# A change to a kernel

A Trainium2 kernel in raw Bass. Each change is traced through the code before it is run; then its result is given, and at the end why.

## The inputs

From the reference program:

~~~python
kernel_name = 'mk_gnn_ffn_d2_gnn_r16_6b0e25'
~~~

The reference program's inputs, by name, type and shape:

~~~text
x: float32 [1250, 768]
src: int32 [40000]
dst: int32 [40000]
L0_gnn_W1s: float32 [768, 768]
L0_gnn_b1s: float32 [768]
L0_gnn_W1d: float32 [768, 768]
L0_gnn_b1d: float32 [768]
L0_gnn_attn1: float32 [8, 96]
L0_gnn_ln1_w: float32 [768]
L0_gnn_ln1_b: float32 [768]
L0_gnn_Wos: float32 [768, 768]
L0_gnn_bos: float32 [768]
L0_gnn_Wod: float32 [768, 768]
L0_gnn_bod: float32 [768]
L0_gnn_attno: float32 [1, 768]
L0_gnn_lno_w: float32 [768]
L0_gnn_lno_b: float32 [768]
L0_ffn_phi: float32 [768, 32, 32]
L0_ffn_scale: float32 [1]
L0_ffn_w1: float32 [32, 768, 192]
L0_ffn_b1: float32 [32, 192]
L0_ffn_w2: float32 [32, 192, 768]
L0_ffn_b2: float32 [32, 768]
L1_gnn_W1: float32 [768, 768]
L1_gnn_b1: float32 [768]
L1_gnn_W2: float32 [768, 768]
L1_gnn_b2: float32 [768]
L1_ffn_router_w: float32 [768, 8]
L1_ffn_router_b: float32 [8]
L1_ffn_w1: float32 [8, 768, 1152]
L1_ffn_b1: float32 [8, 1152]
L1_ffn_w2: float32 [8, 1152, 768]
L1_ffn_b2: float32 [8, 768]
~~~

## The kernel

This version passes the check below. Parts that the changes do not touch are left out, as marked.

~~~python
from contextlib import ExitStack
import concourse.bass as bass
from concourse import mybir
ALU = mybir.AluOpType
ACT = mybir.ActivationFunctionType
AX = mybir.AxisListType
F32 = mybir.dt.float32
I32 = mybir.dt.int32
U32 = mybir.dt.uint32
FR = mybir.dt.float32r
F16, BF16 = mybir.dt.float16, mybir.dt.bfloat16
U16 = mybir.dt.uint16
P = 128
NODES, D = 1250, 768
# ... lines 15 to 18 left out
EDGES = 40000
WIDE, NARROW = 4, P // 4
# ... lines 21 to 24 left out
TILES = WIDE_GROUPS * WIDE
# ... lines 26 to 28 left out
NEAR_VISITS = -(-EDGES // P) + NEAR_BLOCKS - 1
# ... lines 30 to 32 left out
NEAR_LIST = VN * VQ
assert VQ <= P
PAIR_VISITS = -(-EDGES // (2 * P)) + NB - 1
PAIR_RING = 8
# ... lines 37 to 41 left out
HEADS = 8
BANK = 512
ds = bass.ds
def bcast(ap, axis, n):
    new = ap.unsqueeze(axis)
    shape = list(new.shape)
    shape[axis] = n
    return new.broadcast_to(shape)
class Chain:
    def __init__(self, eng, sem):
        self.eng, self.sem, self.base, self.i, self.per, self.n = eng, sem, 0, None, 0, 0
# ... lines 53 to 62 left out
        at = self.base + self.n
        self.eng.wait_ge(self.sem, at if self.i is None else self.i * self.per + at)
        return ins
class Scope(ExitStack):
# ... lines 67 to 74 left out
    def sb(self, name, shape, dt=F32):
        return self.enter_context(self.nc.sbuf_tensor(f"{self.name}_{name}", shape, dt))
    def ps(self, name, shape):
        return self.enter_context(self.nc.psum_tensor(f"{self.name}_{name}", shape, F32))
    def sem(self, name):
        self.sems.append(self.nc.alloc_semaphore(f"{self.name}_{name}"))
        return self.sems[-1]
def head_width(heads):
    he = D // heads + 3
# ... lines 84 to 96 left out
        last = nc.vector.bn_aggr(W.mv[:, b, :], st[:, b])
# ... lines 98 to 111 left out
        to, at = H[:, b, :], X[:, b, 0:D]
        if dealt:
            to, at = to.rearrange("p (k q) -> p k q", k=KD), at.rearrange("p (q k) -> p k q", k=KD)
        last = nc.vector.tensor_scalar(to, at, W.mv[:, b, 0:1], W.rstd[:, b:b + 1], ALU.subtract, ALU.mult)
# ... lines 116 to 126 left out
def inverse_roots(nc, dve, chain, W, val, root, out):
    W.n += 1
    dve.sem_inc(W.s_val, 1)
# ... lines 130 to 139 left out
def setup(nc, R, x, src, dst):
    EARLY = 3
    LISTS = ((1, 6, NEAR_LIST), (2, 7, PAIR_VISITS), (WIDE, 5, WIDE_VISITS))
    with Scope(nc, "set") as c:
        rows = c.sb("rows", [TQ, 2, 4, P], I32)
# ... lines 145 to 151 left out
        before = [c.sb(f"before{n}", [TQ, 4, visits], BF16) for n, (_, _, visits) in enumerate(LISTS)]
# ... lines 153 to 173 left out
        s_before, s_units, s_hot, s_lists, s_local = (c.sem(n) for n in ("before", "units", "hot", "listed", "local"))
# ... lines 175 to 208 left out
        def _(dve):
# ... lines 210 to 271 left out
            dve.sem_inc(s_local, 1)
# ... lines 273 to 330 left out
GATHERED = 8
# ... lines 332 to 345 left out
def project(nc, R, name, weights, table, biases, attn, heads):
    hd, he = D // heads, head_width(heads)
    width = heads * he
    with Scope(nc, name) as c:
        w = [c.sb("w0", [P, KD, D]), R.X[:, 0:KD, :]]
        bias = [c.sb(f"bias{j}", [P, D]) for j in range(2)]
        spare = R.L[:].rearrange("p h n -> p (h n)")
        at, rows, dest = (spare[:, n * D:(n + 1) * D] for n in range(3))
# ... lines 354 to 356 left out
        psT = [c.ps(f"psT{s}", [P, 2, BANK]) for s in range(2)]
        psO = [c.ps(f"psO{j}", [P, 2, BANK]) for j in range(2)]
        s_w, s_b, s_v = [c.sem(f"weights{j}") for j in range(2)], c.sem("biases"), c.sem("v")
        s_rows, s_turn, s_turned, s_mm, s_taken, s_out, s_store = (c.sem(x) for x in ("rows", "turn", "turned", "mm", "taken", "out", "store"))
# ... lines 361 to 364 left out
        def _(sp):
            for j in range(2):
                for k in range(KD):
                    sp.dma_start(w[j][:, k, :], weights[j][k * P:(k + 1) * P, :]).then_inc(s_w[j], 16)
                if j == 0:
# ... lines 370 to 372 left out
                    sp.wait_ge(s_w[0], 16 * KD)
            for s in range(2):
                sp.dma_start(R.dsts[:, s, :], R.near_rows[s * 4:s * 4 + 4, :].rearrange("k p -> (k p)").partition_broadcast(P)).then_inc(R.s_dsts[s], 16)
            for b in range(NB):
# ... lines 377 to 384 left out
                sp.sem_inc(s_free, 1)
            sp.wait_ge(s_store, 16 * (1 + NB))
        @block.scalar
        def _(act):
            act.sem_inc(s_store, 16)
            act.sem_inc(s_free, 1)
            act.sem_inc(s_turn, 1)
            act.sem_inc(s_turned, 2)
            with act.Fori(0, NB // 2) as i:
                for s in range(2):
                    b = i * 2 + s
                    act.wait_ge(s_turn, b + 1)
                    nc.scalar.copy(rows, blk(R.H, b)).then_inc(s_rows, 1)
                    act.wait_ge(s_turn, b + 2)
                    act.wait_ge(s_mm, b * 4 + 4)
                    nc.scalar.copy(rowsT[s][:].rearrange("p (a k) q -> p a (k q)", a=2), psT[s][:, :, 0:HALF]).then_inc(s_turned, 1)
# ... lines 401 to 408 left out
        def _(dve):
            chain = Chain(dve, s_v)
            dve.sem_inc(s_mm, 8)
            dve.sem_inc(s_taken, 4)
# ... lines 413 to 417 left out
            if he > hd + 3:
                nc.vector.memset(outs[:, :, hd + 3:he], 0.0)
            for r in (high_, low_):
                cols = byhead(r[:].bitcast(F32))
                nc.vector.memset(cols[:, :, hd:he], 0.0)
# ... lines 423 to 427 left out
            if he > hd + 3:
                nc.vector.memset(scaled[:, :, hd + 3:he], 0.0)
# ... lines 430 to 435 left out
            with dve.Fori(0, NB) as b:
# ... lines 437 to 441 left out
                for a in range(2):
# ... lines 443 to 445 left out
                    p, q = (t.rearrange("p (h e) -> p h e", h=hh) for t in (psO[0][:, a, 0:HALF], bias[0][:, cut]))
# ... lines 447 to 450 left out
                for a in range(2):
                    cut, some = slice(a * HALF, (a + 1) * HALF), slice(a * hh, (a + 1) * hh)
                    dve.wait_ge(s_mm, b * 4 + a + 11)
                    nc.vector.tensor_tensor(dest[:, cut], psO[1][:, a, 0:HALF], bias[1][:, cut], ALU.add).then_inc(s_taken, 1)
# ... lines 455 to 464 left out
        def _(pe):
# ... lines 466 to 471 left out
            def multiply(b, s):
                pe.wait_ge(s_turned, b + 3)
                for j in range(2):
                    pe.wait_ge(s_w[j], 16 * KD)
                    for a in range(2):
                        pe.wait_ge(s_taken, b * 4 + j * 2 + a + 1)
                        for k in range(KD):
                            last = nc.tensor.matmul(psO[j][:, a, 0:HALF], rowsT[s][:, k, :], w[j][:, k, a * HALF:(a + 1) * HALF],
# ... lines 480 to 490 left out
def logits_copied(nc, R, name, fs, heads, begun):
    hd, he = D // heads, head_width(heads)
    width = heads * he
    half = width // 2
    RING = GATHERED
    PAIRS = BATCHES // 2
    with Scope(nc, name) as c:
        at, away, one, spread = R.at, R.away, R.one, R.spread
        g, s_g = gathered(R, width), R.s_near
        dsts, s_d = R.dsts, R.s_dsts
        zr = c.sb("zr", [P, 4, width])
        psZ = [c.ps(f"psZ{k}", [P, 2, BANK]) for k in range(4)]
# ... lines 503 to 506 left out
        def _(sp):
            def load(t, s):
                sp.wait_ge(s_away, t + 1)
                sp.dma_start(dsts[:, s, :], R.near_rows[0:NEAR_VISITS].rearrange("(t k) p -> t (k p)", k=4)[ds(t, 1), :].squeeze(0).partition_broadcast(P)).then_inc(s_d[s], 16)
# ... lines 511 to 515 left out
        def _(act):
            act.sem_inc(s_spread, 3)
            act.sem_inc(s_away, 3)
            act.sem_inc(s_mm, 8)
# ... lines 520 to 527 left out
            def copy(n, j, i):
                act.wait_ge(s_g[j], i * 16 + 16)
                act.wait_ge(s_part, n + 1)
                nc.scalar.copy(psZ[j % 4][:, 1, 0:half], g[:, j, half:width]).then_inc(s_copied, 1)
            act.wait_ge(s_begun, 1)
            with act.Fori(0, PAIRS) as i:
                for s in range(2):
                    t = i * 2 + s + 1
                    copy(i * 8 + s * 4, s * 4, i)
                    distances(t, 1 - s, i + s)
                    copy(i * 8 + s * 4 + 1, s * 4 + 1, i)
                    copy(i * 8 + s * 4 + 2, s * 4 + 2, i)
                    one_hots(t, 1 - s)
                    copy(i * 8 + s * 4 + 3, s * 4 + 3, i)
            for j in range(4):
                copy(BATCHES * 4 - 4 + j, j, PAIRS)
        @block.gpsimd
        def _(pool):
            first_gathers(nc, R, fs, width, begun, RING)
            for n in range(RING, NEAR_VISITS):
                pool.wait_ge(s_mm, n - RING + 9)
                nc.gpsimd.indirect_dma_start(
                    out=g[:, n % RING, :], out_offset=None, in_=fs,
                    in_offset=bass.IndirectOffsetOnAxis(ap=R.near_src[:, n:n + 1], axis=0)).then_inc(s_g[n % RING], 16)
        @block.vector
        def _(dve):
            chain = Chain(dve, s_v)
            dve.sem_inc(s_part, 4)
            chain(nc.vector.memset(R.L[:, :, NEAR_VISITS:NEAR_LIST], 0.0))
            def reduce(n, j):
                k = j % 4
                dve.wait_ge(s_mm, n + 9)
                if heads > 1:
                    for h in range(heads):
                        lo, hi = h * he, (h + 1) * he
                        last = nc.vector.scalar_tensor_tensor(out=zr[:, k, lo:hi], in0=psZ[k][:, lo // half, lo % half:lo % half + he], scalar=0.0, in1=at[:, lo:hi],
                                                              op0=ALU.max, op1=ALU.mult, accum_out=R.L[:, h, ds(n, 1)])
                else:
                    last = nc.vector.scalar_tensor_tensor(out=zr[:, k, :].rearrange("p (a e) -> p a e", a=2), in0=psZ[k][:, :, 0:half], scalar=0.0,
                                                          in1=at[:].rearrange("p (a e) -> p a e", a=2), op0=ALU.max, op1=ALU.mult, accum_out=R.L[:, 0, ds(n, 1)])
# ... lines 568 to 575 left out
        def _(pe):
            def visit(n, j, t):
                k = j % 4
                b = pe.value_load(R.near_block[0:1, ds(n, 1)], min_val=0, max_val=NEAR_BLOCKS - 1)
                if k == 0:
                    pe.wait_ge(s_spread, t + 3)
                pe.wait_ge(s_copied, n + 1)
                rows = R.fd[:, ds(b, 1), :].squeeze(1)
                nc.tensor.matmul(psZ[k][:, 0, 0:half], spread[:, j // 4, k, :], rows[:, 0:half], start=True, stop=True)
                nc.tensor.matmul(psZ[k][:, 1, 0:half], spread[:, j // 4, k, :], rows[:, half:width], start=False, stop=True, skip_group_check=True)
                nc.tensor.matmul(psZ[k][:, 0, 0:half], R.ident[:], g[:, j, 0:half], start=False, stop=True, skip_group_check=True).then_inc(s_mm, 1)
# ... lines 587 to 589 left out
            with pe.Fori(0, PAIRS) as i:
                for j in range(8):
                    visit(i * 8 + j, j, i * 2 + j // 4)
            for j in range(4):
                visit(BATCHES * 4 - 4 + j, j, BATCHES - 1)
def edge_softmax(nc, R, name, heads, summed, table=None, width=0):
    W = P + 2
    with Scope(nc, name) as c:
        S = c.sb("S", [VQ, VN, heads, W])
# ... lines 599 to 606 left out
        banks = c.ps("banks", [P, 8, BANK])
# ... lines 608 to 625 left out
        def _(pe):
            for q in range(VN):
                for h in range(heads):
                    n = q * heads + h
                    t = nc.tensor.transpose(banks[0:VQ, n // 4, n % 4 * P:(n % 4 + 1) * P], R.L[:, h, q * VQ:(q + 1) * VQ], R.ident[:])
# ... lines 631 to 642 left out
            for q in range(VN):
# ... lines 644 to 646 left out
                else:
                    lo, hi = (0, 2 * PAIR_VISITS) if q == 0 else (max(0, q * VQ - NEAR_BLOCKS), min(2 * PAIR_VISITS, q * VQ + VQ + 2 * NB))
# ... lines 649 to 654 left out
        def _(act):
            act.wait_ge(s_same, 1)
            for q in range(VN):
                nc.scalar.copy(pen[:, 1, q, :, 1:P], bcast(same[:, q], 1, heads)).then_inc(s_pen, 1)
            if summed:
                for b in range(NB):
                    nc.scalar.activation(R.sums[:, b].rearrange("p (c i) -> p c i", c=NB), bcast(R.ident[:], 1, NB), ACT.Copy, scale=0.0).then_inc(s_empty, 1)
# ... lines 662 to 664 left out
            for h in range(heads):
                act.wait_ge(s_ret, h + 1)
                cols = TILES if summed else NEAR_VISITS
                nc.scalar.copy(R.L[:, h, 0:cols], banks[:, h, 0:cols]).then_inc(s_retd, 1)
        @block.gpsimd
        def _(pool):
# ... lines 671 to 675 left out
            else:
# ... lines 677 to 679 left out
                for n in range(PAIR_RING):
# ... lines 681 to 684 left out
        def _(dve):
# ... lines 686 to 701 left out
            dve.sem_inc(s_same, 1)
            for q in range(VN):
                nc.vector.tensor_copy(pen[:, 0, q, :, 2:P + 1], bcast(same[:, q], 1, heads))
# ... lines 705 to 708 left out
            for q in range(VN):
                nc.vector.tensor_copy(sides[:, q, 2, :], R.ends[:, 0, q, 1:2].broadcast_to([VQ, heads]))
                nc.vector.tensor_copy(sides[:, q, 3, :], R.ends[:, 0, q, P:P + 1].broadcast_to([VQ, heads]))
# ... lines 712 to 715 left out
            for n in range(max(1, VN * heads // 4)):
                dve.wait_ge(s_turn, n + 1)
                to = S[:, n * 4 // heads, n * 4 % heads:n * 4 % heads + 4, 1:P + 1] if heads > 1 else S[:, :, 0, 1:P + 1]
                less = bcast(lost[:, n * 4 // heads, :], 1, 4) if heads > 1 else lost[:]
# ... lines 720 to 723 left out
            for q in it:
                next(it)
                nc.vector.tensor_copy(sides[:, q, 0, :], run[:, 0, :, P:P + 1].squeeze(2))
                chain(nc.vector.tensor_copy(sides[:, q, 1, :], run[:, 1, :, 1:2].squeeze(2)))
            dve.sem_inc(s_side, 1)
# ... lines 729 to 735 left out
            nc.vector.tensor_tensor(whole, dfirst, dlast, ALU.is_equal)
            nc.vector.tensor_tensor(cont[:, 0:T1], dfirst[:, 1:NEAR_LIST], dlast[:, 0:T1], ALU.is_equal)
            chain(nc.vector.memset(cont[:, T1:NEAR_LIST], 0.0))
            chain(nc.vector.tensor_scalar(nocont[:, 0:T1], cont[:, 0:T1], -NEG, NEG, ALU.mult, ALU.add))
            nc.vector.tensor_tensor(a[:, 3, 1:NEAR_LIST], whole[:, 1:NEAR_LIST], cont[:, 0:T1], ALU.mult)
            nc.vector.tensor_tensor(a[:, 4, 0:NEAR_LIST], whole, cont, ALU.mult)
            chain(nc.vector.memset(a[:, 3, 0:1], 0.0))
            chain(nc.vector.tensor_scalar(a[:, 3:5, :], a[:, 3:5, :], -NEG, NEG, ALU.mult, ALU.add))
            nc.vector.tensor_tensor_scan(seen[:, 0, :], a[:, 3, :], last, NEG, ALU.add, ALU.max)
            chain(nc.vector.tensor_tensor_scan(seen[:, 1, ::-1], a[:, 4, ::-1], first[:, ::-1], NEG, ALU.add, ALU.max))
            nc.vector.memset(carry[:, 0, 0:1], NEG)
            chain(nc.vector.memset(carry[:, 1, T1:NEAR_LIST], NEG))
            nc.vector.tensor_tensor(carry[:, 0, 1:NEAR_LIST], seen[:, 0, 0:T1], a[:, 2, 0:T1], ALU.add)
            chain(nc.vector.tensor_tensor(carry[:, 1, 0:T1], seen[:, 1, 1:NEAR_LIST], a[:, 2, 0:T1], ALU.add))
            dve.sem_inc(s_carry, 1)
            dve.wait_ge(s_back, 1)
            back = psC[0:VQ, 0:2 * VN * heads].rearrange("p (j q h) -> p j q h", j=2, q=VN)
            nc.vector.tensor_copy(S[:, :, :, 0:1], back[:, 0].unsqueeze(3))
            chain(nc.vector.tensor_copy(S[:, :, :, P + 1:W], back[:, 1].unsqueeze(3)))
            it = scans()
            for q in it:
                next(it)
                w = S[:, q, :, 1:P + 1]
                chain(nc.vector.scalar_tensor_tensor(out=w, in0=run[:, 1, :, 1:P + 1], scalar=NEG / 8, in1=w, op0=ALU.max, op1=ALU.subtract))
                dve.sem_inc(s_exp, 1)
def aggregate(nc, R, name, table, width, heads):
# ... lines 762 to 774 stand in the diff
        block = c.enter_context(nc.Block())
        @block.gpsimd
        def _(pool):
            nc.gpsimd.memset(R.acc[:, OWN:NB], 0.0).then_inc(s_cleared, 1)
            for n in range(RING, 2 * PAIR_VISITS):
                pool.wait_ge(s_mm, n - RING + 1 + 8)
                nc.gpsimd.indirect_dma_start(
                    out=g[:, n % RING, 0:width], out_offset=None, in_=table,
                    in_offset=bass.IndirectOffsetOnAxis(ap=R.pair_src[:, n:n + 1], axis=0)).then_inc(s_g[n % RING], 16)
        @block.vector
        def _(dve):
# ... lines 786 to 845 stand in the diff
    BATCH = NB // 2
    fetches, by_scalar = (2, 1, 2, 2), (1, 1, 1, 0)
    SCALAR = sum(by_scalar)
    with Scope(nc, name) as c:
        nodes, one = c.sb("nodes", [P, ROWS], F16), c.sb("one", [P, 1])
        srcf, minus = c.sb("src", [P, TILES]), c.sb("minus", [P, TILES])
        weight = c.sb("weight", [P, TILES, 2], F16)
        away = c.sb("away", [P, ROWS], F16)
        pick = [c.sb(f"pick{j}", [P, WIDE - fetches[j], ROWS], F16) for j in range(DEEP)]
        fetched = [nc.alloc_sbuf_tensor_at(f"{name}_fetched{j}", [P, fetches[j], ROWS], F16, offset=room + sum(fetches[0:j]) * ROWS * 2) for j in range(DEEP - 1)]
        fetched.append(c.sb(f"fetched{DEEP - 1}", [P, fetches[DEEP - 1], ROWS], F16))
        sel = c.sb("sel", [P, DEEP, WIDE, 3, NARROW], F16)
        psC = [c.ps(f"psC{j}", [P, 2, BANK]) for j in range(DEEP)]
        s_v, s_nodes, s_cast, s_minus, s_away, s_eq, s_sel, s_pick, s_mm = (
            c.sem(n) for n in ("v", "nodes", "cast", "minus", "away", "eq", "sel", "pick", "mm"))
        s_part, s_add, s_rows, s_x = c.sem("part"), c.sem("add"), c.sem("rows"), c.sem("x")
        s_fetched = [c.sem(f"fetched{f}") for f in range(DEEP)]
        block = c.enter_context(nc.Block())
        def group_of(eng, v):
            return eng.value_load(R.wide_group[0:1, ds(v, 1)], min_val=0, max_val=WIDE_GROUPS - 1)
        @block.sync
        def _(sp):
            sp.dma_start(rows, table.rearrange("(b p) d -> p b d", p=P)).then_inc(s_rows, 16)
            sp.dma_start(R.X[:, 0:LENT, :], x[0:LENT * P, :].rearrange("(b p) d -> p b d", p=P)).then_inc(s_x, 16)
            sp.wait_ge(s_rows, 16)
            sp.wait_ge(s_x, 16)
# ... lines 872 to 882 left out
        def _(act):
# ... lines 884 to 886 left out
            def make(i, j):
                v, n = i * DEEP + j, i * SCALAR + j
                grp = group_of(act, v)
                act.wait_ge(s_pick, n + 1)
                nc.scalar.activation(away[:], nodes[:], ACT.Abs, bias=minus[:, ds(grp * WIDE, 1)]).then_inc(s_away, 1)
                act.wait_ge(s_mm, v + 1)
                act.wait_ge(s_away, n + 1)
                nc.scalar.activation(pick[j][:, 0, :], away[:], ACT.Relu, scale=-1.0, bias=one[:]).then_inc(s_pick, 1)
            act.sem_inc(s_pick, 1)
            with act.Fori(0, WIDE_VISITS // DEEP) as i:
                for j in range(SCALAR):
                    make(i, j)
            for j in range(min(SCALAR, WIDE_VISITS % DEEP)):
                make(WIDE_VISITS // DEEP, j)
        @block.vector
        def _(dve):
# ... lines 903 to 906 left out
            dve.sem_inc(s_cast, 1)
            w = R.L[:, 0, 0:TILES]
# ... lines 909 to 911 left out
            dve.sem_inc(s_mm, DEEP)
            dve.sem_inc(s_add, DEEP)
            groups, blocks = ([dve.alloc_register(f"{name}_{what}{j}") for j in range(DEEP)] for what in ("group", "block"))
            def place(v, j):
                dve.reg_load(groups[j], R.wide_group[0:1, ds(v, 1)])
                dve.reg_mov(blocks[j], v - dve.snap(groups[j]))
            def make(v, j):
                grp = dve.snap(groups[j], min_val=0, max_val=WIDE_GROUPS - 1)
                own_block = dve.snap(blocks[j], min_val=0, max_val=WIDE_BLOCKS - 1)
                dve.wait_ge(s_mm, v + 1)
                own = sel[:, j, :, 2, :]
                nc.vector.tensor_tensor(own, bcast(nodes[:, ds(own_block * NARROW, NARROW)], 1, WIDE), bcast(R.dst[:, ds(grp * WIDE, WIDE)], 2, NARROW), ALU.is_equal).then_inc(s_eq, 1)
                for k in range(by_scalar[j], WIDE - fetches[j]):
                    nc.vector.tensor_scalar(pick[j][:, k, :], nodes[:], srcf[:, ds(grp * WIDE + k, 1)], None, ALU.is_equal)
                dve.wait_ge(s_eq, v + 1)
                nc.vector.tensor_tensor(sel[:, j, :, 0:2, :], bcast(own, 2, 2), bcast(weight[:, ds(grp * WIDE, WIDE), :], 3, NARROW), ALU.mult).then_inc(s_sel, 1)
            def add(v, j):
                own_block = dve.snap(blocks[j], min_val=0, max_val=WIDE_BLOCKS - 1)
                sums, counts = (t[:, :, ds(own_block * NARROW, NARROW)].rearrange("p (a b) q -> p a b q", a=2) for t in (R.sums, R.counts))
                high, low, edges = (psC[j][:, :, 0:BATCH * 3 * NARROW].rearrange("p a (b k q) -> p a b k q", b=BATCH, k=3)[:, :, :, k, :] for k in range(3))
                dve.wait_ge(s_mm, v + 1 + DEEP)
                dve.wait_ge(s_add, v + DEEP)
                nc.vector.tensor_tensor(sums, sums, low, ALU.add).then_inc(s_part, 1)
                nc.vector.tensor_tensor(counts, counts, edges, ALU.add)
                dve.wait_ge(s_part, v + 1)
                nc.vector.tensor_tensor(sums, sums, high, ALU.add).then_inc(s_add, 1)
            AHEAD = DEEP - 1
            STEPS = WIDE_VISITS - AHEAD
            def step(v, j):
# ... lines 941 to 943 left out
                make(v + AHEAD, ahead)
            for j in range(AHEAD):
                place(j, j)
                make(j, j)
# ... lines 948 to 954 left out
            dve.wait_ge(s_add, WIDE_VISITS + DEEP)
        @block.tensor
        def _(pe):
            def multiply(i, j):
                v, n = i * DEEP + j, fetches[j]
                pe.wait_ge(s_add, v + 1)
# ... lines 961 to 964 left out
                for b in range(NB):
                    to = psC[j][:, b // BATCH, b % BATCH * 3 * NARROW:(b % BATCH + 1) * 3 * NARROW]
                    for k in range(WIDE):
                        own = pick[j][:, k, b * P:(b + 1) * P] if k < WIDE - n else fetched[j][:, k - WIDE + n, b * P:(b + 1) * P]
                        last = nc.tensor.matmul(to, own, sel[:, j, k].rearrange("p k q -> p (k q)"), start=(k == 0), stop=(k == WIDE - 1))
# ... lines 970 to 975 left out
def finish_project(nc, R, name, heads, acc, weight, bias, weights, table, biases, attn):
    hd, he = D // heads, head_width(heads)
    width = head_width(1)
    AHEAD = 2
    with Scope(nc, name) as c:
        W = Roots(c)
        spare = R.L[:].rearrange("p h n -> p (h n)")
# ... lines 983 to 987 left out
        plus, at = [R.X[:, KD + j, :] for j in range(2)], R.X[:, KD + 2, :]
# ... lines 989 to 991 left out
        psT = [c.ps(f"psT{s}", [P, 2, BANK]) for s in range(2)]
        psO = [c.ps(f"psO{j}", [P, 2, BANK]) for j in range(2)]
        s_ln, s_w, s_b, s_v = c.sem("norm"), [c.sem(f"weights{j}") for j in range(2)], c.sem("biases"), c.sem("v")
# ... lines 995 to 1000 left out
        def _(sp):
            sp.dma_start(wt, weight.partition_broadcast(P)).then_inc(s_ln, 16)
            sp.dma_start(bs[:], bias.partition_broadcast(P)).then_inc(s_ln, 16)
            for j in range(2):
                for k in range(KD):
                    sp.dma_start(w[j][:, k, :], weights[j][k * P:(k + 1) * P, :]).then_inc(s_w[j], 16)
# ... lines 1007 to 1012 left out
            for b in range(NB):
# ... lines 1014 to 1021 left out
                sp.sem_inc(s_free, 1)
            sp.wait_ge(s_store, 16 * NB)
        @block.scalar
        def _(act):
# ... lines 1026 to 1035 left out
            def turned(b):
# ... lines 1037 to 1039 left out
                nc.scalar.copy(rowsT[b % 2][:].rearrange("p (a k) q -> p a (k q)", a=2), psT[b % 2][:, :, 0:HALF]).then_inc(s_turned, 1)
# ... lines 1041 to 1061 left out
        def _(dve):
# ... lines 1063 to 1066 left out
            for r in (high, low):
                cols = r[:].bitcast(F32)
                nc.vector.memset(cols[:, D:width], 0.0)
            nc.vector.memset(R.one[:], 1.0).then_inc(s_one, 1)
            degree, inverse = c_degree[:], R.dinv[:]
            chain(nc.vector.tensor_scalar(degree, acc[:, :, heads * he:heads * he + 1].squeeze(2), 1.0, None, ALU.add))
            by_head = acc[:, :, 0:heads * he].rearrange("p b (h e) -> p b h e", h=heads)
            chain(nc.vector.tensor_scalar(den[:], by_head[:, :, :, hd:hd + 1], 1e-30, None, ALU.max))
            chain(nc.vector.reciprocal(den[:], den[:]))
            def divide(b):
                nc.vector.tensor_tensor(v[b % 2][:].rearrange("p (h e) -> p h e", h=heads), by_head[:, b, :, 0:hd], den[:, b].broadcast_to([P, heads, hd]), ALU.mult).then_inc(s_low, 1)
            def normalise(b):
# ... lines 1079 to 1081 left out
                dve.sem_inc(s_done, 1)
# ... lines 1083 to 1088 left out
                dve.sem_inc(s_val, 1)
# ... lines 1090 to 1102 left out
            def project(b):
# ... lines 1104 to 1108 left out
                for a in range(2):
                    cut = slice(a * HALF, (a + 1) * HALF)
                    dve.wait_ge(s_mm, b * 4 + a + 1)
                    nc.vector.tensor_tensor(out[:, cut], psO[0][:, a, 0:HALF], plus[0][:, cut], ALU.add).then_inc(s_taken, 1)
# ... lines 1113 to 1115 left out
                for a in range(2):
                    cut = slice(a * HALF, (a + 1) * HALF)
                    dve.wait_ge(s_mm, b * 4 + a + 3)
                    nc.vector.tensor_tensor(dest[:, cut], psO[1][:, a, 0:HALF], plus[1][:, cut], ALU.add).then_inc(s_taken, 1)
# ... lines 1120 to 1153 left out
        def _(pe):
# ... lines 1155 to 1161 left out
            def multiply(b, j):
                pe.wait_ge(s_turned, b + 1)
                if b == 0:
                    pe.wait_ge(s_w[j], 16 * KD)
                for a in range(2):
                    if b:
                        pe.wait_ge(s_taken, (b - 1) * 4 + j * 2 + a + 1)
                    for k in range(KD):
                        last = nc.tensor.matmul(psO[j][:, a, 0:HALF], rowsT[b % 2][:, k, :], w[j][:, k, a * HALF:(a + 1) * HALF], start=(k == 0), stop=(k == KD - 1))
# ... lines 1171 to 1181 left out
def mix_soft(nc, R, name, rows, store, phi, weight, bias, scale, disp, comb, normed, ph, squares, sums):
    LAG = 5
    MIXED = ((0, HALF), (HALF, D + 4))
    with Scope(nc, name) as c:
# ... lines 1186 to 1193 left out
        psM = [c.ps(f"psM{s}", [P, 2, BANK]) for s in range(2)]
        psT = c.ps("psT", [P, 2, BANK])
        psL = c.ps("psL", [P, 2, BANK])
# ... lines 1197 to 1201 left out
        s_rows, s_turn, s_turned, s_mm, s_sub, s_exp = (c.sem(x) for x in ("rows", "turn", "turned", "mm", "sub", "exp"))
# ... lines 1203 to 1221 left out
        def _(act):
# ... lines 1223 to 1241 left out
            def turned(b):
# ... lines 1243 to 1245 left out
                nc.scalar.copy(rowsT[b % 2][:].rearrange("p (a k) q -> p a (k q)", a=2), turned_of[b][:, :, 0:HALF]).then_inc(s_turned, 1)
# ... lines 1247 to 1275 left out
        def _(dve):
# ... lines 1277 to 1288 left out
            def divisors(b):
# ... lines 1290 to 1294 left out
                dve.sem_inc(s_den, 1)
            def finish(b):
# ... lines 1297 to 1303 left out
                dve.sem_inc(s_val, 1)
# ... lines 1305 to 1311 left out
                dve.sem_inc(s_used, 1)
# ... lines 1313 to 1316 left out
                dve.sem_inc(s_val, 1)
# ... lines 1318 to 1321 left out
            def scale_phi():
# ... lines 1323 to 1325 left out
                dve.sem_inc(s_nval, 1)
# ... lines 1327 to 1331 left out
            def subtract_maxima(b):
# ... lines 1333 to 1338 left out
                nc.vector.tensor_tensor(disp[b].rearrange("p (e s) -> p e s", e=EXPERTS), lg, gm[:, q].broadcast_to([P, EXPERTS, SLOTS]), ALU.subtract).then_inc(s_sub, 1)
# ... lines 1340 to 1419 left out
def soft_slots(nc, R, name, normed, disp, slotsT, hidden_weights):
    with Scope(nc, name) as c:
        ps = [c.ps(f"ps{j}", [P, BANK]) for j in range(4)]
        s_mm, s_copy = c.sem("mm"), c.sem("copy")
# ... lines 1424 to 1439 left out
        def _(act):
            for n in range(2 * KD):
                act.wait_ge(s_mm, n + 1)
                nc.scalar.copy(slotsT[:, n // 2, n % 2 * BANK:(n % 2 + 1) * BANK], ps[n % 4][:]).then_inc(s_copy, 1)
def soft_experts(nc, R, name, hidden_weights, b1, w2, b2, slotsT, eo, room, h, comb, spare):
    G, SHARED = EXPERTS // 4, P // 2
    with Scope(nc, name) as c:
# ... lines 1447 to 1490 left out
        def _(dve):
# ... lines 1492 to 1497 left out
            for half in range(2):
                lo, hi, at = half * EXPERTS, (half + 1) * EXPERTS, half * (EXPERTS + EXPERTS // 2)
                nc.vector.tensor_copy(belongs[lo:hi].rearrange("p (e s) -> p e s", s=SLOTS), bcast(R.ident[lo:hi, at:at + EXPERTS // 2], 2, SLOTS)).then_inc(s_belongs, 1)
# ... lines 1501 to 1567 left out
def soft_combine(nc, R, name, comb, eo, sums, st, stored):
    EARLY = slice(0, NB - 1)
    with Scope(nc, name) as c:
        psO = [c.ps(f"psO{s}", [P, 2, BANK]) for s in range(2)]
        val, root, sq = (c.sb(x, [P, NB]) for x in ("val", "root", "sq"))
        s_mm, s_add, s_stats, s_v, s_val, s_root, s_high = (c.sem(x) for x in ("mm", "add", "stats", "v", "val", "root", "high"))
# ... lines 1574 to 1584 left out
        def _(dve):
            chain = Chain(dve, s_v)
            def add(b):
                dve.wait_ge(s_mm, b + 1)
                x = R.X[:, b, :].rearrange("p (a d) -> p a d", a=2)
                nc.vector.scalar_tensor_tensor(out=x, in0=psO[b % 2][:, :, 0:HALF], scalar=sums[:, b:b + 1], in1=x, op0=ALU.mult, op1=ALU.add).then_inc(s_add, 1)
                dve.wait_ge(s_add, b + 2)
                for a in range(2):
                    last = nc.vector.bn_stats(st[:, b, a, :], R.X[:, b, a * HALF:(a + 1) * HALF])
                last.then_inc(s_stats, 1)
            nc.vector.reciprocal(sums[:], sums[:]).then_inc(s_add, 1)
            dve.wait_ge(s_add, 1)
# ... lines 1597 to 1603 left out
            dve.sem_inc(s_val, 1)
# ... lines 1605 to 1613 left out
        def _(pe):
            for b in range(NB):
                if b >= 2:
                    pe.wait_ge(s_add, b)
# ... lines 1618 to 1621 left out
def gcn_layers(nc, R, name, layers):
# ... lines 1623 to 1626 left out
    with Scope(nc, name) as c:
# ... lines 1628 to 1639 left out
        psO = c.ps("psO", [P, 2, BANK])
# ... lines 1641 to 1645 left out
        s_w, s_b, s_x = c.sem("weights"), c.sem("bias"), c.sem("x")
        s_variance, s_rooted, s_normed = c.sem("variance"), c.sem("rooted"), c.sem("normed")
        last_val, last_root, last_sq = place[:, 0:1], total[:, 0:1], upto[:, 0:1]
        s_last, s_last_root, s_row = c.sem("last"), c.sem("last_root"), c.sem("row")
        block = c.enter_context(nc.Block())
        @block.sync
        def _(sp):
            for n, (weight, b) in enumerate(layers):
# ... lines 1654 to 1658 left out
                sp.dma_start(w, weight.rearrange("(k p) d -> p k d", p=P)).then_inc(s_w, 16)
# ... lines 1660 to 1668 left out
        def _(act):
# ... lines 1670 to 1677 left out
            for n in range(2):
                if n:
                    act.wait_ge(s_mix, 3 * KD)
                    for b in range(NB):
                        act.wait_ge(s_out, b * 2 + 2)
                        nc.scalar.copy(R.high[:, b, :], out[:, b, :]).then_inc(s_high, 1)
                for g, (rows, a) in enumerate(((R.high, 0), (R.high, 1), (R.low, 0), (R.low, 1))):
                    act.wait_ge(s_took, 3 + n * 4 + g + 1)
                    nc.scalar.copy(rows[STRIP, NB - 1, a * HALF:(a + 1) * HALF], psO[0:32, a, 0:HALF]).then_inc(s_copied_rows, 1)
                for m, (lo, hi) in enumerate(CHUNKS):
# ... lines 1688 to 1691 left out
                    for k in range(KD):
                        act.wait_ge(s_mix, (n * 3 + m) * KD + k + 1)
                        nc.scalar.copy(sumT[:, k, 0:(hi - lo) * P], psY[k][:, 0:(hi - lo) * P]).then_inc(s_turned, 1)
# ... lines 1695 to 1697 left out
        def _(dve):
# ... lines 1699 to 1717 left out
            def inverse_deviations(g):
# ... lines 1719 to 1723 left out
                dve.sem_inc(s_variance, 1)
# ... lines 1725 to 1752 left out
            dve.sem_inc(s_many, 1)
# ... lines 1754 to 1766 left out
            dve.sem_inc(s_take, 1)
# ... lines 1768 to 1801 left out
        def _(pe):
# ... lines 1803 to 1819 left out
            def rank():
# ... lines 1821 to 1823 left out
                nc.tensor.matmul(psO[:, 1, 0:NB], ones, many[:], start=True, stop=True).then_inc(s_rank, 1)
# ... lines 1825 to 1872 left out
            for n in range(2):
                first_mixes(n)
                pe.wait_ge(s_w, 16 * (n + 1))
# ... lines 1876 to 1888 left out
class ExpertWeights:
# ... lines 1890 to 1898 left out
        rows = self.w1[ds(e, 1)].squeeze(0).rearrange("(k p) h -> p k h", p=P)[:, q * n:(q + 1) * n, :]
# ... lines 1900 to 1902 left out
        rows = self.w2[ds(e, 1)].squeeze(0).rearrange("(k p) d -> p k d", p=P)[:, q * n:(q + 1) * n, :]
        sp.dma_start(self.second[s][:, q * n:(q + 1) * n, :], rows, **how).then_inc(self.s_second[s][q], 16)
    def load_bias(self, sp, s, e, **how):
        sp.dma_start(self.bias[s * SIDE:(s + 1) * SIDE, :], self.b1[ds(e, 1)].squeeze(0).partition_broadcast(SIDE), **how).then_inc(self.s_bias, 16)
def route(nc, R, name, wr, br, rows_table, out, weights):
    with Scope(nc, name) as c:
        w, bias = c.sb("w", [P, KD, ME]), c.sb("bias", [ME, 1])
        restT, lg = c.sb("restT", [P, KD, ROWS - 2 * BANK]), c.sb("lg", [ME, ROWS])
        cols = [weights.first[1][:, :, 0:BANK], weights.first[1][:, :, BANK:2 * BANK], restT[:]]
# ... lines 1912 to 1936 left out
        s_w, s_v, s_c, s_turn, s_turned, s_mm = (c.sem(x) for x in ("weights", "v", "consts", "turn", "turned", "mm"))
# ... lines 1938 to 1942 left out
        def _(sp):
            sp.dma_start(w[:], wr.rearrange("(k p) e -> p k e", p=P)).then_inc(s_w, 16)
            sp.dma_start(bias[:], br.rearrange("(e o) -> e o", o=1)).then_inc(s_w, 16)
# ... lines 1946 to 1973 left out
        def _(dve):
# ... lines 1975 to 1979 left out
            def logit(g):
                lo, hi = g * BANK, min((g + 1) * BANK, ROWS)
                dve.wait_ge(s_mm, g + 1)
                if g == 0:
                    dve.wait_ge(s_w, 32)
# ... lines 1985 to 1995 left out
            dve.sem_inc(s_sub, 1)
# ... lines 1997 to 2015 left out
            dve.sem_inc(s_member, 1)
# ... lines 2017 to 2038 left out
            dve.sem_inc(s_listed, 1)
# ... lines 2040 to 2063 left out
            for n in range(0, PAIRED, PAIRED // 4):
                part = slice(n, n + PAIRED // 4)
                nc.vector.tensor_tensor(in_row[:, part], bcast(R.nodes[:, 0:P], 1, PAIRED // 4), bcast(row_of[:, part], 2, P), ALU.is_equal).then_inc(s_hot, 1)
# ... lines 2067 to 2073 left out
        def _(pe):
# ... lines 2075 to 2080 left out
            def multiply(g):
                lo, hi = g * BANK, min((g + 1) * BANK, ROWS)
                pe.wait_ge(s_turned, hi // P)
                if g == 0:
                    pe.wait_ge(s_w, 32)
# ... lines 2086 to 2114 left out
def experts(nc, R, name, rows_table, weights, b2, out):
    THIRD = MHID // PARTS
    with Scope(nc, name) as c:
        w1t, w2t, s_w1, s_w2 = weights.first, weights.second, weights.s_first, weights.s_second
        b1t, s_b1 = weights.bias, weights.s_bias
        rows = [R.H[:, s, :] for s in range(2)]
# ... lines 2121 to 2127 left out
        s_turn, s_turned, s_h, s_sum, s_gelu, s_cross, s_crossed, s_y, s_add = (
# ... lines 2129 to 2134 left out
        def _(sp):
# ... lines 2136 to 2139 left out
            def load_outer_bias(s, e, **how):
                sp.dma_start(b2t[sides[s], :], b2[ds(e, 1)].squeeze(0).partition_broadcast(SIDE), **how).then_inc(s_b2, 16)
# ... lines 2142 to 2156 left out
            def outer(i, n):
# ... lines 2158 to 2163 left out
                sp.wait_ge(s_add, i + 1)
# ... lines 2165 to 2172 left out
        def _(pool):
# ... lines 2174 to 2181 left out
            for i in range(MP):
                pool.wait_ge(s_scaled, i + 1)
                if i:
                    pool.wait_ge(s_put, 32 * i)
                    pool.sem_inc(s_landed, 1)
# ... lines 2187 to 2195 left out
        def _(act):
            for i in range(MP):
# ... lines 2198 to 2201 left out
                for q in range(PARTS):
                    act.wait_ge(s_cross, i * PARTS + q + 1)
                    n = KH // PARTS
                    nc.scalar.copy(hT[:, q * n:(q + 1) * n, :].rearrange("p k q -> p (k q)"), psT[:, q, 0:n * P]).then_inc(s_crossed, 1)
        @block.vector
        def _(dve):
# ... lines 2208 to 2218 left out
            def finish(i):
# ... lines 2220 to 2223 left out
                nc.vector.tensor_tensor(y[i % 2].rearrange("p (a d) -> p a d", a=2), psY[:, :, 0:HALF], b2t.rearrange("p (a d) -> p a d", a=2), ALU.add).then_inc(s_add, 1)
                dve.wait_ge(s_add, i + 1)
# ... lines 2226 to 2235 left out
        def _(pe):
# ... lines 2237 to 2264 left out
            def outer(i):
                pe.wait_ge(s_crossed, (i + 1) * PARTS)
                if i:
                    pe.wait_ge(s_add, i)
# ... lines 2269 to 2287 left out
def program(nc, A, out):
    with ExitStack() as ctx:
        def sb(name, shape, dt=F32):
            return ctx.enter_context(nc.sbuf_tensor(name, shape, dt))
        class R:
            pass
        R.ident = sb("ident", [P, P])
        R.nodes = sb("nodes", [P, P])
        R.X = sb("X", [P, NB, D])
        h_at = -(-nc.sbuf_base // 32) * 32
        R.H = sb("H", [P, NB, D])
        sb("wider", [P, 8 * NB])
        R.dinv = sb("dinv", [P, NB])
        R.st = sb("st", [P, NB, 2, 6])
        R.mv, R.rstd = sb("mv", [P, NB, 2]), sb("rstd", [P, NB])
        R.eye = nc.dram_tensor("eye", (ROWS, ROWS), F16, kind="Internal").ap()
        stored = nc.dram_tensor("stored", (P, NB, ROWS), U16, kind="Internal").ap()
        R.near_rows = nc.dram_tensor("near_rows", (NEAR_LIST, P), BF16, kind="Internal").ap()
        def table(name, width, rows=ROWS):
# ... lines 2307 to 2314 left out
        with ExitStack() as gat:
            def keep(name, shape, dt=F32):
                return gat.enter_context(nc.sbuf_tensor(name, shape, dt))
# ... lines 2318 to 2332 left out
            R.L = gat.enter_context(nc.sbuf_tensor("L", [P, HEADS, NEAR_LIST], F32))
            apart_sems = gat.enter_context(Scope(nc, "gt"))
            s_dsts = [[apart_sems.sem(f"dsts{n}{s}") for s in range(2)] for n in range(2)]
            R.s_fetched = [apart_sems.sem(f"fetched{j}") for j in range(PAIR_RING)]
# ... lines 2337 to 2339 left out
            for n, heads, ws, wd, bs, bd, at, lw, lb in layers:
# ... lines 2341 to 2344 left out
                if n == 1:
                    R.s_dsts, R.s_near = s_dsts[0], s_nears[0]
                    with nc.sbuf_tensor("fd1", [P, NEAR_BLOCKS, width], FR) as R.fd, nc.sbuf_tensor("dsts1", [P, 2, 4 * P], BF16) as R.dsts, spreading(1, width):
# ... lines 2348 to 2353 left out
                with nc.sbuf_tensor("fd2", [P, NEAR_BLOCKS * width + 16], FR) as fd:
                    R.fd = fd[:, 0:NEAR_BLOCKS * width].rearrange("p (n e) -> p n e", e=width)
                    before, cols, many, lw, lb = first
# ... lines 2357 to 2367 left out
            rows = nc.alloc_sbuf_tensor_at("rows", [P, NB, width], F32, offset=h_at)
# ... lines 2369 to 2396 left out
        with ExitStack() as gcn:
            R.room = gcn.enter_context(nc.sbuf_tensor("room", [P, NB * ROWS], F32, side="right"))
            R.excess = nc.alloc_sbuf_tensor_at("excess", [P, NB, ROWS], BF16, offset=counts_at)
            gcn.enter_context(nc.sbuf_tensor("high_room", [P, (high_at - nc.sbuf_base) // 4 + NB * D], F32))
            R.low = nc.alloc_sbuf_tensor_at("low", [P, NB, D], FR, offset=h_at)
            gcn_layers(nc, R, "gc", ((A["L1_gnn_W1"], A["L1_gnn_b1"]), (A["L1_gnn_W2"], A["L1_gnn_b2"])))
        R.slots = sb("slots", [P, MP, 4], I32)
        R.block_expert = sb("block_expert", [1, MB], I32)
        R.block_fresh = sb("block_fresh", [1, MB], I32)
        rows_table = table("moe_rows", D)
        with Scope(nc, "ew") as c:
            weights = ExpertWeights(c, A["L1_ffn_w1"], A["L1_ffn_w2"], A["L1_ffn_b1"])
# ... lines 2409 to 2429 left out
~~~

## The check

Each version is built for the chip and then run in the instruction-level simulator with its race detector on. The run must end, and the outputs must be finite and agree with the reference within bounds. A version can fail by a data race, a semaphore race, a deadlock, NaN or inf, wrong values, a read of memory that it has not written, or a refusal by the build. The simulator fills memory that was never written with NaN and refuses most reads of bytes that still belong to an earlier tile.

## Change 1, to the kernel above

~~~diff
--- before.py
+++ after.py
@@ -762,13 +762,16 @@
     cols = width + 1
     cuts = [(0, width // 2), (width // 2, cols)]
     he = width // heads
-    RING, DEEP, OWN = PAIR_RING, 4, 3
-    LOOPS = PAIR_VISITS // DEEP
-    TAIL = PAIR_VISITS - LOOPS * DEEP
+    RING, DEEP, BANKS, OWN = PAIR_RING, 4, 3, 3
+    STEP = DEEP * BANKS
+    LOOPS = PAIR_VISITS // STEP
+    TAIL = PAIR_VISITS - LOOPS * STEP
     with Scope(nc, name) as c:
         g, s_g = R.fetched, R.s_fetched
         sel = c.sb("sel", [P, DEEP, 2, P], FR)
-        psO = [c.ps(f"psO{s}", [P, 2, BANK]) for s in range(DEEP)]
+        psO = [c.ps(f"psO{s}", [P, 2, BANK]) for s in range(BANKS)]
+        weights = [c.ps(f"weights{s}", [P, BANK])[:, 0:heads] for s in range(2)]
+        s_weights = c.sem("weights")
         s_v, s_cleared = c.sem("v"), c.sem("cleared")
         s_w = [c.sem(f"w{k}") for k in range(2)]
         s_mm, s_sel, s_add = c.sem("mm"), c.sem("sel"), c.sem("add")
@@ -786,60 +789,71 @@
             chain = Chain(dve, s_v)
             chain(nc.vector.memset(g[:, :, width:cols], 1.0))
             dve.sem_inc(s_mm, 8)
-            dve.sem_inc(s_add, 8)
-            def make(v, j, i):
+            dve.sem_inc(s_add, 2 * BANKS)
+            dve.sem_inc(s_w[0], 2)
+            def make(v, u, i):
+                j = u % DEEP
                 dve.wait_ge(s_mm, v * 2 + 2)
                 nc.vector.tensor_tensor(sel[:, j], bcast(R.nodes[:, 0:P], 1, 2), bcast(R.pair_dst[:, ds(v * 2, 2)], 2, P), ALU.is_equal).then_inc(s_sel, 1)
                 rows = g[:, j * 2, 0:width].rearrange("p (h e) -> p h e", h=heads)
-                dve.wait_ge(s_g[j * 2], i * 16 + 16)
-                nc.vector.tensor_tensor(rows, rows, R.L[:, :, ds(v * 2, 1)].broadcast_to([P, heads, he]), ALU.mult).then_inc(s_w[0], 1)
+                dve.wait_ge(s_g[j * 2], (i * BANKS + u // DEEP) * 16 + 16)
+                dve.wait_ge(s_weights, v + 1)
+                nc.vector.tensor_tensor(rows, rows, bcast(weights[u % 2], 2, he), ALU.mult).then_inc(s_w[0], 1)
             def add(v, j):
                 b = dve.value_load(R.pair_block[0:1, ds(v, 1)], min_val=0, max_val=NB - 1)
-                dve.wait_ge(s_add, v * 2 + 8)
+                dve.wait_ge(s_add, v * 2 + 2 * BANKS)
                 dve.wait_ge(s_mm, v * 2 + 10)
                 for a, (lo, hi) in enumerate(cuts):
                     acc = R.acc[:, ds(b, 1), lo:hi].squeeze(1)
-                    nc.vector.tensor_tensor(acc, acc, psO[j][:, a, 0:hi - lo], ALU.add).then_inc(s_add, 1)
+                    nc.vector.tensor_tensor(acc, acc, psO[j % BANKS][:, a, 0:hi - lo], ALU.add).then_inc(s_add, 1)
             make(0, 0, 0)
             chain(nc.vector.memset(R.acc[:, 0:OWN], 0.0))
             dve.wait_ge(s_cleared, 1)
             with dve.Fori(0, LOOPS) as i:
-                for j in range(DEEP):
-                    make(i * DEEP + j + 1, (j + 1) % DEEP, i + (j + 1) // DEEP)
-                    add(i * DEEP + j, j)
+                for j in range(STEP):
+                    make(i * STEP + j + 1, (j + 1) % STEP, i + (j + 1) // STEP)
+                    add(i * STEP + j, j)
             for j in range(TAIL):
                 if j + 1 < TAIL:
-                    make(LOOPS * DEEP + j + 1, j + 1, LOOPS)
-                add(LOOPS * DEEP + j, j)
-            dve.wait_ge(s_add, PAIR_VISITS * 2 + 8)
+                    make(LOOPS * STEP + j + 1, j + 1, LOOPS)
+                add(LOOPS * STEP + j, j)
+            dve.wait_ge(s_add, (PAIR_VISITS + BANKS) * 2)
         @block.scalar
         def _(act):
-            def weigh(v, j, i):
-                act.wait_ge(s_g[j * 2 + 1], i * 16 + 16)
+            def show(v, j):
+                act.wait_ge(s_w[0], v + 1)
+                nc.scalar.copy(weights[j % 2], R.L[:, :, ds(v * 2, 1)].squeeze(2)).then_inc(s_weights, 1)
+            def weigh(v, u, i):
+                j = u % DEEP
+                act.wait_ge(s_g[j * 2 + 1], (i * BANKS + u // DEEP) * 16 + 16)
                 for h in range(heads):
                     rows = g[:, j * 2 + 1, h * he:(h + 1) * he]
                     last = nc.scalar.activation(rows, rows, ACT.Copy, scale=R.L[:, h, ds(v * 2 + 1, 1)])
                 last.then_inc(s_w[1], 1)
+            show(0, 0)
             with act.Fori(0, LOOPS) as i:
-                for j in range(DEEP):
-                    weigh(i * DEEP + j, j, i)
+                for j in range(STEP):
+                    show(i * STEP + j + 1, j + 1)
+                    weigh(i * STEP + j, j, i)
             for j in range(TAIL):
-                weigh(LOOPS * DEEP + j, j, LOOPS)
+                if j + 1 < TAIL:
+                    show(LOOPS * STEP + j + 1, j + 1)
+                weigh(LOOPS * STEP + j, j, LOOPS)
         @block.tensor
         def _(pe):
             def visit(v, j):
                 pe.wait_ge(s_add, v * 2 + 2)
                 pe.wait_ge(s_sel, v + 1)
                 for k in range(2):
-                    pe.wait_ge(s_w[k], v + 1)
+                    pe.wait_ge(s_w[k], v + (3 if k == 0 else 1))
                     for a, (lo, hi) in enumerate(cuts):
-                        last = nc.tensor.matmul(psO[j][:, a, 0:hi - lo], sel[:, j, k, :].bitcast(F32), g[:, j * 2 + k, lo:hi], start=(k == 0), stop=(k == 1))
+                        last = nc.tensor.matmul(psO[j % BANKS][:, a, 0:hi - lo], sel[:, j % DEEP, k, :].bitcast(F32), g[:, j % DEEP * 2 + k, lo:hi], start=(k == 0), stop=(k == 1))
                     last.then_inc(s_mm, 1)
             with pe.Fori(0, LOOPS) as i:
-                for j in range(DEEP):
-                    visit(i * DEEP + j, j)
+                for j in range(STEP):
+                    visit(i * STEP + j, j)
             for j in range(TAIL):
-                visit(LOOPS * DEEP + j, j)
+                visit(LOOPS * STEP + j, j)
 def edge_sums(nc, R, name, table, rows, x, room):
     UP = 2.0 ** 15
     DEEP = 4
~~~

### Trace

1. The hunks, in order.
- Constants: BANKS=3, STEP=12; LOOPS and TAIL are recomputed.
- PSUM: `psO` falls from 4 tensors to 3. `weights` adds two [P, BANK] tensors sliced to `heads` columns. Semaphore `s_weights` is new.
- Vector: `s_add` starts at 6 and `s_w[0]` at 2. `make` takes u in 0..11 and reads weights from PSUM. `add` uses `psO[j % BANKS]`. The loop is 12 wide.
- Scalar: `show` copies a column of `R.L` to PSUM, and `weigh` gets a new `s_g` count.
- Tensor: the wait on `s_w[0]` becomes v+3, with slots j%3 for `psO` and j%4 for `sel` and `g`.

2. Trip counts. 1250 nodes in blocks of 128 give NB=10. PAIR_VISITS = 157+9 = 166. LOOPS = 166//12 = 13, covering 0..155, and TAIL = 10, covering 156..165. In the last trip (i=12, j=11) `make(156, 0, 13)` runs, and the tail makes 157..165. Every visit is made once. `show` covers 0, then 1..156 in the loop, then 157..165 in the tail, so no column is skipped.

3. PSUM space. A [P, 2, 512] fp32 tensor is two banks, so three take six. Each [P, 512] tensor fills one bank, so two more make eight, which is all of them. The old four tensors also took eight. Does a Vector read ever share a bank with the Scalar write? The two weight tensors occupy separate whole banks, so only the reuse of one tensor needs an order; step 5 tests that.

4. Operand legality. `nc.scalar.copy(weights[j % 2], R.L[:, :, ds(v * 2, 1)].squeeze(2))` writes fp32 to PSUM, a 4-byte dtype, with shape [P, 8] on both sides if `heads` is 8. `R.L` has HEADS=8 on that axis. The removed multiply broadcast the same slice to `[P, heads, he]`, which could not fit a smaller `heads`, so the call has 8. The new multiply has `rows` in SBUF and `bcast(weights[u % 2], 2, he)`, which unsqueezes [P, 8] to [P, 8, 1] and broadcasts it to [P, 8, he]. The Trainium skill's PSUM page allows a VectorE instruction one tensor input from PSUM, and there is exactly one. The values are a plain fp32 copy, so the products keep their meaning.

5. Weights ring. Can `show(v)` overwrite a bank that `make(v-2)` still reads? It waits for `s_w[0]` >= v+1. After `make(v-2)` completes the count is 2+(v-1) = v+1.
- v=0 and v=1 wait for 1 and 2, met by `dve.sem_inc(s_w[0], 2)`.
- v=2 waits for 3, which is `make(0)`.
- v=156 waits for 157 = 2+155, so `make(154)` is done.

In the other direction, `make(v)` waits for `s_weights` >= v+1, which is `show(v)` completed. Parity: the loop passes j+1 up to 12 to `show`, and `make` gets (j+1)%12. For j=11 both give index 0, and v=12(i+1) is even. The write, the read and the next write of each bank are therefore ordered.

6. Does the PE wait on `s_w[0]` still mean this visit's rows? For k=0 it is v+3, and after `make(v)` the count is 2+v+1. For k=1 it is v+1 on `s_w[1]`, which has no initial credit. Both are exact. Only the Vector queue increments `s_w[0]`. The credit precedes `make(0)`, whose multiply cannot start before `show(0)`, which needs the credit. No later increment can stand in for an earlier one.

7. `psO` ring. `visit(v)` reuses the bank pair of v-3, since 12 is a multiple of 3. It waits for `s_add` >= 2v+2. After `add(v-3)` the count is 6+2(v-2) = 2v+2, exact. For v=3 this is 8 = 6+2, `add(0)` complete. `add(v)` waits for 2v+6, all earlier adds, and for `s_mm` >= 2v+10 = 8+2(v+1), its own matmuls. The final wait is (166+3)*2 = 338 = 6+332. Consecutive accumulation groups lie in different banks, and `start=(k == 0)` opens each one after its bank was read.

8. `sel` and `g` rings stay four deep. `make(v)` waits for `s_mm` >= 2v+2 = 8+2(v-3), so `visit(v-4)` is done with the slot. The gather count is the use number v//4:
- v=11: (0*3+2)*16+16 = 48, the third use.
- `make` at the loop end with i=0: u=0, argument 1, (3+0)*16+16 = 64, the fourth use, v=12.
- v=164: u=8, LOOPS=13, (39+2)*16+16 = 672 = 16*42, and 164//4 = 41.

PE uses `j % DEEP`, matching v%4 because 12 is a multiple of 4. The gathers' guard `n - RING + 1 + 8` is untouched and still counts two matmul increments per visit.

9. Can the new link between Vector and Scalar close a cycle? `make(v+1)` needs `show(v+1)`, which follows `weigh(v-1)` on the Scalar queue and needs `make(v-1)`. `weigh(v-1)` needs gather 2v-1, which needs `s_mm` >= 2v, meaning `visit(v-5)`. `visit(v-5)` needs `make(v-5)`, `weigh(v-5)` and `add(v-8)`. All of these lie earlier in their queues. `visit(v)` needs `add(v-3)`, while `add(v-3)` follows `make(v-2)`, which needs `visit(v-6)`. At the start, `show(0)` needs only the credit, given before `make(0)`; `show(1)` also needs only the credit. Every chain traced here leads back in v, so the chain progresses through the last tail visit.

10. Moved read of `R.L`. Vector used to read the even columns, and now Scalar does. Scalar already read the odd columns in `weigh` in the same block, so the softmax result already reaches that engine. The highest even column is 330, the column the removed line read. Nothing in the printed block writes `R.L`.

11. Builder resources. `add` calls `dve.value_load` 12 times in the loop and 10 in the tail, where it was 4 and 2. `logits_copied` makes 12 such calls on PE. How the builder frees those registers is not printed, so this stays an open risk and not a finding. One more semaphore is added in a scope that holds few; the total is not visible.

12. Weighing. No count, bank or shape was found wrong. The riskiest new access is the Scalar write into `weights[j % 2]` while Vector reads there; `act.wait_ge(s_w[0], v + 1)` together with `dve.wait_ge(s_weights, v + 1)` closes it. What remains is a build limit on registers through the longer unroll. The forecast is a pass.

Verdict before the run: it passes the check (chance of passing: 86 in 100).

### Result

The version passed the check. It also gave the right result on a Trainium2 chip.

## Why change 1 passed

A near version failed with a data race:

~~~text
PsumBankConflict: PSUM bank conflict (core 0): Activation WRITE(a1_psO0) and the earlier PE WRITE(a1_psO0) both use PSUM bank 0, partitions 0-31, and nothing orders them: the earlier instruction is PE instruction #1433 and engine Activation is only synchronized with PE instructions through #1430.
Prior Instruction I-5447 :  PE Matmult wait:S[a1_w1]>=R[PE_tmp_5438] out=[dt.float32@a1_psO0_set:[[1024, 128], [1, 396]]] in=[dt.float32@X_set+793:[[7680, 128], [1, 396]], dt.float32@a1_sel_set+128:[[1024, 128], [1, 128]]] start_tensor_calc=False stop_tensor_calc=True tile_size=(128, 128) tile_position=(0, 0) 
[cut]
~~~

From that version to this one:

~~~diff
--- before.py
+++ after.py
@@ -763,16 +763,16 @@
     cuts = [(0, width // 2), (width // 2, cols)]
     he = width // heads
-    RING, DEEP, OWN = PAIR_RING, 4, 3
-    LOOPS = PAIR_VISITS // DEEP
-    TAIL = PAIR_VISITS - LOOPS * DEEP
+    RING, DEEP, BANKS, OWN = PAIR_RING, 4, 3, 3
+    STEP = DEEP * BANKS
+    LOOPS = PAIR_VISITS // STEP
+    TAIL = PAIR_VISITS - LOOPS * STEP
     with Scope(nc, name) as c:
         g, s_g = R.fetched, R.s_fetched
         sel = c.sb("sel", [P, DEEP, 2, P], FR)
-        psO = [c.ps(f"psO{s}", [P, 2, BANK]) for s in range(DEEP)]
+        psO = [c.ps(f"psO{s}", [P, 2, BANK]) for s in range(BANKS)]
+        weights = [c.ps(f"weights{s}", [P, BANK])[:, 0:heads] for s in range(2)]
+        s_weights = c.sem("weights")
         s_v, s_cleared = c.sem("v"), c.sem("cleared")
         s_w = [c.sem(f"w{k}") for k in range(2)]
-        s_weights = c.sem("weights")
-        at = -(-(cols - width // 2) // 8) * 8
-        weights = [psO[j][:, 0, at:at + heads] for j in range(DEEP)]
         s_mm, s_sel, s_add = c.sem("mm"), c.sem("sel"), c.sem("add")
         block = c.enter_context(nc.Block())
@@ -790,52 +790,54 @@
             chain(nc.vector.memset(g[:, :, width:cols], 1.0))
             dve.sem_inc(s_mm, 8)
-            dve.sem_inc(s_add, 8)
-            dve.sem_inc(s_w[0], DEEP)
-            def make(v, j, i):
+            dve.sem_inc(s_add, 2 * BANKS)
+            dve.sem_inc(s_w[0], 2)
+            def make(v, u, i):
+                j = u % DEEP
                 dve.wait_ge(s_mm, v * 2 + 2)
                 nc.vector.tensor_tensor(sel[:, j], bcast(R.nodes[:, 0:P], 1, 2), bcast(R.pair_dst[:, ds(v * 2, 2)], 2, P), ALU.is_equal).then_inc(s_sel, 1)
                 rows = g[:, j * 2, 0:width].rearrange("p (h e) -> p h e", h=heads)
-                dve.wait_ge(s_g[j * 2], i * 16 + 16)
+                dve.wait_ge(s_g[j * 2], (i * BANKS + u // DEEP) * 16 + 16)
                 dve.wait_ge(s_weights, v + 1)
-                nc.vector.tensor_tensor(rows, rows, bcast(weights[j], 2, he), ALU.mult).then_inc(s_w[0], 1)
+                nc.vector.tensor_tensor(rows, rows, bcast(weights[u % 2], 2, he), ALU.mult).then_inc(s_w[0], 1)
             def add(v, j):
                 b = dve.value_load(R.pair_block[0:1, ds(v, 1)], min_val=0, max_val=NB - 1)
-                dve.wait_ge(s_add, v * 2 + 8)
+                dve.wait_ge(s_add, v * 2 + 2 * BANKS)
                 dve.wait_ge(s_mm, v * 2 + 10)
                 for a, (lo, hi) in enumerate(cuts):
                     acc = R.acc[:, ds(b, 1), lo:hi].squeeze(1)
-                    nc.vector.tensor_tensor(acc, acc, psO[j][:, a, 0:hi - lo], ALU.add).then_inc(s_add, 1)
+                    nc.vector.tensor_tensor(acc, acc, psO[j % BANKS][:, a, 0:hi - lo], ALU.add).then_inc(s_add, 1)
             make(0, 0, 0)
             chain(nc.vector.memset(R.acc[:, 0:OWN], 0.0))
             dve.wait_ge(s_cleared, 1)
             with dve.Fori(0, LOOPS) as i:
-                for j in range(DEEP):
-                    make(i * DEEP + j + 1, (j + 1) % DEEP, i + (j + 1) // DEEP)
-                    add(i * DEEP + j, j)
+                for j in range(STEP):
+                    make(i * STEP + j + 1, (j + 1) % STEP, i + (j + 1) // STEP)
+                    add(i * STEP + j, j)
             for j in range(TAIL):
                 if j + 1 < TAIL:
-                    make(LOOPS * DEEP + j + 1, j + 1, LOOPS)
-                add(LOOPS * DEEP + j, j)
-            dve.wait_ge(s_add, PAIR_VISITS * 2 + 8)
+                    make(LOOPS * STEP + j + 1, j + 1, LOOPS)
+                add(LOOPS * STEP + j, j)
+            dve.wait_ge(s_add, (PAIR_VISITS + BANKS) * 2)
         @block.scalar
         def _(act):
-            def weigh(v, j, i):
-                act.wait_ge(s_g[j * 2 + 1], i * 16 + 16)
+            def show(v, j):
+                act.wait_ge(s_w[0], v + 1)
+                nc.scalar.copy(weights[j % 2], R.L[:, :, ds(v * 2, 1)].squeeze(2)).then_inc(s_weights, 1)
+            def weigh(v, u, i):
+                j = u % DEEP
+                act.wait_ge(s_g[j * 2 + 1], (i * BANKS + u // DEEP) * 16 + 16)
                 for h in range(heads):
                     rows = g[:, j * 2 + 1, h * he:(h + 1) * he]
                     last = nc.scalar.activation(rows, rows, ACT.Copy, scale=R.L[:, h, ds(v * 2 + 1, 1)])
                 last.then_inc(s_w[1], 1)
-            def show(v, j):
-                act.wait_ge(s_w[0], v + 1)
-                nc.scalar.copy(weights[j], R.L[:, :, ds(v * 2, 1)].squeeze(2)).then_inc(s_weights, 1)
             show(0, 0)
             with act.Fori(0, LOOPS) as i:
-                for j in range(DEEP):
-                    show(i * DEEP + j + 1, (j + 1) % DEEP)
-                    weigh(i * DEEP + j, j, i)
+                for j in range(STEP):
+                    show(i * STEP + j + 1, j + 1)
+                    weigh(i * STEP + j, j, i)
             for j in range(TAIL):
                 if j + 1 < TAIL:
-                    show(LOOPS * DEEP + j + 1, j + 1)
-                weigh(LOOPS * DEEP + j, j, LOOPS)
+                    show(LOOPS * STEP + j + 1, j + 1)
+                weigh(LOOPS * STEP + j, j, LOOPS)
         @block.tensor
         def _(pe):
@@ -844,13 +846,13 @@
                 pe.wait_ge(s_sel, v + 1)
                 for k in range(2):
-                    pe.wait_ge(s_w[k], v + 1 + (DEEP if k == 0 else 0))
+                    pe.wait_ge(s_w[k], v + (3 if k == 0 else 1))
                     for a, (lo, hi) in enumerate(cuts):
-                        last = nc.tensor.matmul(psO[j][:, a, 0:hi - lo], sel[:, j, k, :].bitcast(F32), g[:, j * 2 + k, lo:hi], start=(k == 0), stop=(k == 1))
+                        last = nc.tensor.matmul(psO[j % BANKS][:, a, 0:hi - lo], sel[:, j % DEEP, k, :].bitcast(F32), g[:, j % DEEP * 2 + k, lo:hi], start=(k == 0), stop=(k == 1))
                     last.then_inc(s_mm, 1)
             with pe.Fori(0, LOOPS) as i:
-                for j in range(DEEP):
-                    visit(i * DEEP + j, j)
+                for j in range(STEP):
+                    visit(i * STEP + j, j)
             for j in range(TAIL):
-                visit(LOOPS * DEEP + j, j)
+                visit(LOOPS * STEP + j, j)
 def edge_sums(nc, R, name, table, rows, x, room):
     UP = 2.0 ** 15
~~~

The easiest place to break is the Scalar write into PSUM. In the near version `weights = [psO[j][:, 0, at:at + heads] for j in range(DEEP)]` put the weights in spare columns of the matmul banks. `show(v)` waited only for `s_w[0]` >= v+1 with a credit of 4, so only for `make(v-4)`. That says nothing about `visit(v-4)`, whose matmuls write the same bank. The message names such a pair: an Activation write to `a1_psO0` against a PE matmul there. Its wait on `a1_w1` and its `a1_sel` offset of 128 mark it as a k=1 matmul of slot 0. Disjoint columns do not help. The message and the Trainium skill's PSUM page both go by bank and partitions.

This version keeps six banks for three `psO` tensors and gives `c.ps(f"weights{s}", [P, BANK])` one whole bank each, eight in all. PE never touches those two, so only Scalar writes and Vector reads meet there. `act.wait_ge(s_w[0], v + 1)` with credit 2 means `make(v-2)` has finished reading, and `dve.wait_ge(s_weights, v + 1)` means the write has landed. The cost is a `psO` ring of three, matched by `dve.sem_inc(s_add, 2 * BANKS)` and `j % BANKS`.

The trace in hindsight. The forecast was right. Steps 3 and 5 decided it: whole banks apart from the matmuls, then the two waits that order each reuse (v=156 waits for 157 = 2+155). Step 4 took `heads` as 8 from the removed broadcast rather than from a printed call; the message's 396 columns agree, since 8 heads of 99 give 792 and half is 396. Step 11 left the builder's registers and the semaphore total open on unprinted lines; the pass settles both. The run on a chip gave the right result too.

To carry over. When a change lets ScalarE or VectorE write small operands into PSUM, check which engines touch that whole bank and partitions, not just those columns, and whether the writer's wait covers the matmuls as well as the reader of the operand.
